# A change to a kernel

A Trainium2 kernel in Tile. Each change is traced through the code before it is run; then its result is given, and at the end why.

## The inputs

From the reference program:

~~~python
kernel_name = 'mk_metaformer_d2_conv_nchw256_5c52e0'
~~~

The reference program's inputs, by name, type and shape:

~~~text
x: float32 [4, 256, 32, 32]
L0_conv_qkv_w: float32 [512, 256]
L0_conv_qkv_b: float32 [512]
L0_conv_proj_w: float32 [256, 256]
L0_conv_proj_b: float32 [256]
L0_conv_pe_w: float32 [256, 1, 3, 3]
L0_conv_pe_b: float32 [256]
L0_conv_g1_w: float32 [128, 256]
L0_conv_g1_b: float32 [128]
L0_conv_g2_w: float32 [1, 128]
L0_conv_g2_b: float32 [1]
L0_ffn_router_w: float32 [8, 256]
L0_ffn_w1: float32 [8, 256, 256]
L0_ffn_b1: float32 [8, 256]
L0_ffn_w2: float32 [8, 256, 256]
L0_ffn_b2: float32 [8, 256]
L1_conv_A_log: float32 [256, 16]
L1_conv_D: float32 [256]
L1_conv_W_delta: float32 [256, 256]
L1_conv_b_delta: float32 [256]
L1_conv_W_B: float32 [256, 16]
L1_conv_W_C: float32 [256, 16]
L1_ffn_Wr: float32 [256, 8]
L1_ffn_br: float32 [8]
L1_ffn_ln_g: float32 [8, 256]
L1_ffn_ln_b: float32 [8, 256]
L1_ffn_W1: float32 [8, 256, 1024]
L1_ffn_b1: float32 [8, 1024]
L1_ffn_W2: float32 [8, 1024, 256]
L1_ffn_b2: float32 [8, 256]
~~~

## The kernel

This version passes the check below. Parts that the changes do not touch are left out, as marked.

~~~python
import math
from contextlib import ExitStack
from itertools import chain
import concourse.bass as bass
import concourse.tile as tile
from concourse import mybir
from concourse.bass import ts
from concourse.masks import make_identity
from concourse._compat import with_exitstack
F32 = mybir.dt.float32
F16 = mybir.dt.float16
BF16 = mybir.dt.bfloat16
# ... lines 13 to 17 left out
PSUM = bass.MemoryType.PSUM
P = 128
B = 4
C = 256
CT = C // P
HW = 32
L = HW * HW
# ... lines 25 to 34 left out
NS = 16
SCALE = KD ** -0.5
T = 256
# ... lines 38 to 41 left out
NUMBERS = 1152
W = C + 2
W0 = C + 3
FIRST, SECOND = (2 * (i + 1) * L // T + E - 1 for i in range(2))
# ... lines 46 to 48 left out
QS = 2.0 ** -10
# ... lines 50 to 57 left out
def metaformer(ctx: ExitStack, tc: tile.TileContext, t: dict, out: bass.AP):
    nc = tc.nc
    cons = ctx.enter_context(tc.tile_pool(name="cons", bufs=1))
    ident = cons.tile([P, P], F32, tag="ident", name="ident")
# ... lines 62 to 72 left out
    def load(pool, name, shape, src=None, eng=None):
        w = pool.tile(shape, F32, tag=name, name=name)
        (eng or nc.scalar).dma_start(w, t[name] if src is None else src)
        return w
    def load_rows(pool, name, cols):
        return load(pool, name, [P, CT, cols], t[name].rearrange("(c p) o -> p c o", p=P))
    def layer_norm_steps(dst, src, eps, room, psum, tag):
        sq = room("ln_sq")
        for h in range(NHALF):
            cols = ts(h, HALF)
# ... lines 83 to 94 left out
        ve, sd, r0, rr, rs = (room(f"ln_{i}") for i in ("ve", "sd", "r0", "rr", "rs"))
# ... lines 96 to 111 left out
    def layer_norm(dst, src, eps, pool, psum, tag):
        for _ in layer_norm_steps(dst, src, eps, lambda n: pool.tile([P, CT, L] if n == "ln_sq" else [P, NT], F32,
                                                                     tag=n, name=n), psum, tag):
            pass
    dram = ctx.enter_context(tc.tile_pool(name="slots", bufs=1, space=bass.MemoryType.DRAM))
# ... lines 117 to 127 left out
    with ExitStack() as st:
        wp = st.enter_context(tc.tile_pool(name="a_w", bufs=1))
# ... lines 130 to 136 left out
        pe_w = load(wp, "pe_w", [P, CT, 9])
        pe_b = load(wp, "pe_b", [P, CT])
        g1b = load(wp, "g1b", [P, 1])
        g2 = load(wp, "g2", [P, 1])
        g2b = load(wp, "g2b", [P, 1])
        nc.vector.tensor_scalar(bqk[:, 0:2], bqk[:, 0:2], QS, None, ALU.mult)
        drop = wp.tile([P, P], BF16, tag="drop", name="drop")
        nc.vector.tensor_scalar(drop, ident, -BIG * QS, None, ALU.mult)
# ... lines 145 to 163 left out
        p2 = st.enter_context(tc.tile_pool(name="a_p2", bufs=2))
# ... lines 165 to 180 left out
        class Group:
            def __init__(self, b, g):
                self.b, self.g = b, g
            def steps(self, pause=False):
# ... lines 185 to 188 left out
                for dst, i in ((self.q, g), (self.k, 2 + g)):
                    for h in range(NHALF):
# ... lines 191 to 195 left out
                        if dst is self.q:
                            nc.scalar.activation(dst[:, ts(h, HALF)], qp, AF.Identity, bias=bqk[:, i : i + 1],
                                                 scale=QS)
# ... lines 199 to 203 left out
                for h in range(NHALF):
                    tp = bank("ktp")
                    for i in range(4):
                        nc.tensor.transpose(tp[:, ts(i, P)], self.k[:, ts(h * 4 + i, P)], ident)
                    yield True
                    nc.scalar.copy(kT[:, ts(h, 4), :].rearrange("p a b -> p (a b)"), tp)
# ... lines 210 to 235 left out
                sd = p2.tile([P, NT, 4], F32, tag="sd", name="sd", bufs=1)
                nc.vector.tensor_tensor(sd, mo[:, 0], mo[:, 0], ALU.mult)
                nc.vector.tensor_tensor(sd, mo[:, 1], sd, ALU.subtract)
                nc.vector.tensor_scalar(sd, sd, 0.0, None, ALU.max)
                root = p2.tile([P, NT, 4], F32, tag="root", name="root", bufs=1)
                nc.vector.tensor_scalar(root.bitcast(I32), sd.bitcast(I32), 0.5, ROOT_BITS, ALU.mult, ALU.add)
                inv = p2.tile([P, NT, 4], F32, tag="inv", name="inv", bufs=1)
                nc.vector.reciprocal(inv, root)
                nc.vector.tensor_tensor(inv, inv, sd, ALU.mult)
                nc.vector.tensor_tensor(sd, root, inv, ALU.add)
                self.small = p2.tile([P, NT, 4], F32, tag="small", name="small")
                nc.vector.tensor_scalar(self.small, mo[:, 1], 100.0 * QS * QS, None, ALU.is_le)
                if pause:
# ... lines 249 to 252 left out
                nc.vector.scalar_tensor_tensor(t0, sd, half_z, mo[:, 0], ALU.mult, ALU.add)
                nc.vector.tensor_scalar(sd, sd, rate, None, ALU.mult)
                nc.vector.tensor_tensor(self.around[:, :, 0, 0, :], t0, sd, ALU.subtract)
                nc.vector.tensor_tensor(self.around[:, :, 1, 0, :], t0, sd, ALU.add)
                for e in range(2):
                    nc.vector.tensor_copy(self.around[:, :, e, 1, :], ends[:, e])
        class Image:
            def __init__(self, b):
                self.b, self.vT = b, [None, None]
            def values(self, g):
                b = self.b
                self.vT[g] = wk.tile([P, NT, P], F32, tag=f"vT{g}", name="vT")
                for r in range(NT // 4):
# ... lines 266 to 273 left out
                    nc.scalar.copy(self.vT[g][:, ts(r, 4), :].rearrange("p n c -> p (n c)"), vp)
                    yield False
            def taps(self, c):
# ... lines 277 to 279 left out
                for k in range(9):
                    nc.gpsimd.tensor_scalar(diag[:, k, :], ident, pe_w[:, c, k : k + 1], None, ALU.mult)
                yield None
                return diag
            def rest(self):
                b = self.b
                vpad = wk.tile([P, CT, HW + 2, HW + 2], F32, tag="vpad", name="vpad")
                nc.gpsimd.memset(vpad, 0.0)
                diag = yield from self.taps(0)
                for c in range(CT):
                    for h in range(NHALF):
# ... lines 291 to 295 left out
                        nc.scalar.activation(vpad[:, c, 1 + 16 * h : 17 + 16 * h, 1 : HW + 1],
                                             vp.rearrange("p (r w) -> p r w", w=HW), AF.Identity,
                                             bias=bv_col[:, c : c + 1])
                        yield False
                for c in range(CT):
                    if c:
                        diag = yield from self.taps(c)
                    for h in range(NHALF):
                        ap_ = bank("ap_")
                        for k in range(9):
                            ky, kx = divmod(k, 3)
                            nc.tensor.matmul(ap_, diag[:, k, :],
                                             vpad[:, c, 16 * h + ky : 16 * h + ky + 16, kx : kx + HW],
# ... lines 309 to 335 left out
        class Half:
            def __init__(self, i, b, g, a, n):
                self.i, self.b, self.g, self.a, self.n = i, b, g, a, n
                self.lane, self.m = i % 2, a * 2 + n
                self.sp, self.s = [], []
            def row(self, r):
                return self.s[r // 2][:, r % 2]
            def count_act(self, r, thr, u):
                junk = p2.tile([P, L], I8, tag="junk_a", name="junk_a", bufs=1)
                nc.scalar.activation(junk, self.row(r), AF.Sign, bias=thr, scale=-1.0, accum_out=u)
# ... lines 346 to 357 left out
            def scores(self, h):
                sp = [wide_ps("sp").rearrange("p (j k) -> p j k", j=2) for _ in range(2)]
# ... lines 360 to 363 left out
            def take(self, e):
                self.s.append(wk.tile([P, 2, L], F32, tag="s", name="s_n", bufs=8))
                for h in range(NHALF):
                    nc.scalar.copy(self.s[e][:, :, ts(h, HALF)], self.sp[h][e])
# ... lines 368 to 399 left out
            def mask(self, after):
                self.drops = []
                for r in range(4):
                    dr = wk.tile([P, L], BF16, tag=f"dr{self.n}{r}", name="dr", bufs=2 - self.n)
                    ins = nc.gpsimd.tensor_scalar(dr, self.row(r), self.last[:, r : r + 1], None, ALU.is_lt)
                    if r == 0 and after is not None:
# ... lines 406 to 437 left out
        class Pair:
            def __init__(self, halves, image):
                self.halves, self.image = halves, image
                self.b, self.g, self.a, self.group = halves[0].b, halves[0].g, halves[0].a, halves[0].group
            def weights(self, mp):
                group = self.group
                self.sT = [wide_ps("sT").rearrange("p (j m q) -> p j m q", j=2, m=2) for _ in range(2)]
# ... lines 445 to 454 left out
            def exps(self):
                self.ex = []
                for e in range(2):
                    self.ex.append(p2.tile([P, 2, 2, 2 * P], F32, tag="ex", name="ex", bufs=3))
                    nc.scalar.activation(self.ex[e], self.sT[e], AF.Exp, scale=SCALE / QS)
# ... lines 460 to 485 left out
        def plan(first, needed, steps, places=range(PLACES)):
            todo.append([first, needed, steps, False, places])
        for b in range(B):
            i = b * PER
            plan((i + 4) * PLACES + 3, i + 8, groups[b, 1].steps())
            plan((i + 8) * PLACES, i + 13, images[b].values(1))
            if b + 1 < B:
                plan((i + 12) * PLACES + 3, i + 16, groups[b + 1, 0].steps())
# ... lines 494 to 497 left out
        def beside(i, place=None):
            place_now[0] = place or 0
            while True:
                ready = [w for w in todo if w[0] <= i * PLACES + (place or 0) and (place is None or place in w[4])]
                w = next((w for w in todo if w[3]), None) or min(ready, key=lambda w: w[1], default=None)
                if w is None:
# ... lines 504 to 506 left out
                except StopIteration:
                    todo.remove(w)
                    if place is None:
                        return
                    w[3] = False
                if w[3] is not False:
                    return
        def due(i):
            while any(w[1] <= i for w in todo):
                beside(i)
# ... lines 517 to 521 left out
        def turn(i):
# ... lines 523 to 530 left out
            beside(i, 0)
# ... lines 532 to 548 left out
            beside(i, 1)
# ... lines 550 to 558 left out
            beside(i, 2)
# ... lines 560 to 573 left out
            beside(i, 3)
# ... lines 575 to 582 left out
            beside(i, 4)
# ... lines 584 to 594 left out
        def normed(b):
            x_in = wide("x_in")
            nc.sync.dma_start(x_in, image(b))
            yield from layer_norm_steps(x[b], x_in, 1e-6, lambda n: wide(n) if n == "ln_sq" else
# ... lines 599 to 612 left out
        def thresholds():
# ... lines 614 to 653 left out
            nc.scalar.activation(rate, zz, AF.Exp, scale=0.5)
# ... lines 655 to 662 left out
        with tc.manual_schedule():
            norms = [normed(b) for b in range(B)]
            gates = [gated(b) for b in range(B)]
            lead = [groups[0, 0].steps(pause=True), images[0].values(0)]
            def beside_norms():
                while lead[0] is not None:
                    went = next(lead[0], "end")
                    if went is None:
                        lead.append(lead.pop(0))
                        if lead[0] is None:
                            return
                    if went == "end":
                        lead[0] = None
                    if went is True:
# ... lines 677 to 683 left out
            for gate in gates:
                for _ in range(3):
                    next(gate, None)
                    beside_norms()
            while lead[0] is not None:
                beside_norms()
            aim, aim_lo, aim_hi, z, half_z, rate, ends = thresholds()
            for _ in lead[1]:
# ... lines 692 to 705 left out
    def attention_by_bits(st):
        wp = st.enter_context(tc.tile_pool(name="a_w", bufs=1))
# ... lines 708 to 713 left out
        bqk = load(wp, "bqk", [P, 4])
        bv_row = load(wp, "bv_row", [1, C])
        bv_col = load(wp, "bv_col", [P, CT])
        bproj = load(wp, "bproj", [P, CT])
        pe_w = load(wp, "pe_w", [P, CT, 9])
        pe_b = load(wp, "pe_b", [P, CT])
        g1b = load(wp, "g1b", [P, 1])
        g2 = load(wp, "g2", [P, 1])
        g2b = load(wp, "g2b", [P, 1])
        diag = wp.tile([P, CT, 9, P], F32, tag="diag", name="diag")
        for c in range(CT):
            for k in range(9):
                nc.gpsimd.tensor_scalar(diag[:, c, k, :], ident, pe_w[:, c, k : k + 1], None, ALU.mult)
# ... lines 727 to 733 left out
        p2 = st.enter_context(tc.tile_pool(name="a_p2", bufs=2))
        with tc.For_i(0, B, 1) as b:
            nc.sync.dma_start(xb, t["x"][bass.ds(b, 1)].rearrange("o (c p) n -> p (o c) n", p=P))
            layer_norm(xn, xb, 1e-6, wk, ps1, "m")
            vpad = wk.tile([P, CT, HW + 2, HW + 2], F32, tag="vpad", name="vpad")
            nc.gpsimd.memset(vpad, 0.0)
            for c in range(CT):
                for h in range(NHALF):
# ... lines 742 to 745 left out
                    nc.scalar.activation(
                        vpad[:, c, 1 + 16 * h : 17 + 16 * h, 1 : HW + 1],
                        vp.rearrange("p (r w) -> p r w", w=HW), AF.Identity, bias=bv_col[:, c : c + 1])
            vT = wk.tile([P, NT, C], F32, tag="vT", name="vT")
            for n in range(NT):
# ... lines 751 to 754 left out
                nc.scalar.copy(vT[:, n, :], vp)
            oT = wk.tile([P, NT, C], F32, tag="oT", name="oT")
            for g in range(2):
# ... lines 758 to 766 left out
                for j in range(4):
# ... lines 768 to 770 left out
                    for n in range(NT):
# ... lines 772 to 776 left out
                        nc.scalar.copy(s_n, sp)
# ... lines 778 to 805 left out
                    for n in range(NT):
# ... lines 807 to 810 left out
                        nc.scalar.activation(pr, s[n], AF.Exp, bias=top[:, one], scale=SCALE)
# ... lines 812 to 822 left out
                        for h in range(NHALF):
                            tp = ps1.tile([P, 4, P], F32, tag="tp", name="tp")
                            for i in range(4):
                                nc.tensor.transpose(tp[:, i, :], pr[:, ts(h * 4 + i, P)], ident)
                            nc.scalar.copy(pT[:, ts(h, 4), :], tp)
# ... lines 828 to 835 left out
            for c in range(CT):
                for h in range(NHALF):
                    ap_ = ps1.tile([P, HALF], F32, tag="m", name="ap_")
                    for k in range(9):
                        ky, kx = divmod(k, 3)
                        nc.tensor.matmul(ap_, diag[:, c, k, :],
                                         vpad[:, c, 16 * h + ky : 16 * h + ky + 16, kx : kx + HW],
                                         start=(k == 0), stop=False)
                    for i in range(4):
                        nc.tensor.matmul(ap_[:, ts(i, P)], oT[:, h * 4 + i, ts(c, P)], ident,
# ... lines 846 to 859 left out
    with tc.tile_pool(name="g_ps", bufs=1, space=PSUM) as pool_p, tc.tile_pool(name="g_sb", bufs=1) as pool_s:
# ... lines 861 to 871 left out
    rw1 = load(cons, "rw1", [P, CT, E], t["wr1"].rearrange("(c p) o -> p c o", p=P))
    brs = load(cons, "brs", [P, E], t["br1"][0].partition_broadcast(P))
    rw0 = load(cons, "rw0", [P, CT, E], t["rw0"].rearrange("(c p) o -> p c o", p=P))
# ... lines 875 to 877 left out
    slot = kept("slot", [2, NT], I32)
# ... lines 879 to 886 left out
    before = kept("before", [P])
# ... lines 888 to 905 left out
    class Tiles:
        def __init__(self, name, size):
            self.size = size
            self.expert = kept(f"{name}_expert", [size])
            self.which = rt.tile([1, 2, size], I32, tag=f"{name}_which", name=f"{name}_which")
        def fill(self, room, tiles, begun):
            ends, leap = room([E]), room([E])
            past, use, block = room([self.size, E]), room([self.size, E]), room([self.size])
# ... lines 914 to 929 left out
        def fill_in_phases(self, room, upto, psum, tag):
            V = PHASES * E
            both, ends, base, leap, past = (room([V]) for _ in range(5))
            pair, over = room([2]), room([1])
# ... lines 934 to 952 left out
            for _ in range(PHASES - 1):
# ... lines 954 to 957 left out
            for k in range(2):
                nc.tensor.matmul(rows[:, k], pair[:, k : k + 1].to_broadcast([P, P]), ident, start=True, stop=True)
# ... lines 960 to 963 left out
    def route(b, layer, tok, slot, space, psum, tag, keep_hots=None, keep_rank=None):
        used = 0
        def room(shape):
            nonlocal used
            size = math.prod(shape)
# ... lines 969 to 973 left out
        eq, hot1, hot2 = room([NT, E]), *(keep_hots or (room([NT, E]), room([NT, E])))
        red, m1, m2 = room([NT]), room([NT]), room([NT])
# ... lines 976 to 981 left out
        if layer == 0:
            nc.vector.tensor_reduce(m1, lg1, AX.X, ALU.max)
            nc.vector.tensor_tensor(lg1, lg1, m1.unsqueeze(2).to_broadcast(wide), ALU.subtract)
            nc.scalar.activation(lg1, lg1, AF.Exp)
# ... lines 986 to 1006 left out
        else:
            nc.vector.tensor_tensor(m2, m2, m1, ALU.subtract)
            nc.scalar.activation(m2, m2, AF.Exp)
        both, tote, keep, cum = room([NT, E]), room([E, NT]), room([E, NT]), room([E, NT])
# ... lines 1011 to 1019 left out
        place, pick, slotf = room([E, NT]), room([NT, E]), room([NT])
# ... lines 1021 to 1029 left out
        nc.vector.tensor_tensor_scan(cum.rearrange("p e n -> p (e n)"), keep.rearrange("p e n -> p (e n)"),
                                     tote.rearrange("p e n -> p (e n)"), 0.0, ALU.mult, ALU.add)
        nc.vector.tensor_tensor(place, place, cum, ALU.add)
        nc.vector.tensor_tensor(place, place, tote, ALU.subtract)
        rank = place if keep_rank is None else keep_rank
        nc.vector.tensor_tensor(rank, place, count.unsqueeze(2).to_broadcast([P, E, NT]), ALU.add)
        nc.vector.tensor_tensor(place, rank, region.unsqueeze(2).to_broadcast([P, E, NT]), ALU.add)
        nc.vector.tensor_tensor(count, count, cum[:, :, NT - 1], ALU.add)
# ... lines 1038 to 1047 left out
        more, tiles, left = room([E, BLOCKS]), room([E]), room([E])
        counts = count.unsqueeze(2).to_broadcast([P, E, BLOCKS])
        limits = marks.unsqueeze(1).to_broadcast([P, E, BLOCKS])
        if layer == 0:
# ... lines 1052 to 1054 left out
            if b == B - 1:
                every.fill_in_phases(room, tiles0, psum, tag)
        elif b == B - 2:
            nc.vector.tensor_tensor(more, counts, limits, ALU.is_ge)
            nc.vector.tensor_reduce(tiles, more, AX.X, ALU.add)
            ends = early.fill(room, tiles, done)
# ... lines 1061 to 1065 left out
        else:
# ... lines 1067 to 1070 left out
            ends = late.fill(room, tiles, done)
            nc.vector.tensor_scalar(extra, ends[0:1, E - 1 : E], USUAL - EARLY + 0.5, None, ALU.is_gt)
    def norm(b, layer, tok, pool, psum, tag, raw_tag, d):
        rw = (rw0, rw1)[layer]
        for h in range(NHALF):
            cols = ts(h, HALF)
            mean = psum.tile([P, HALF], F32, tag=tag, name="nm_mean")
            for c in range(CT):
                nc.tensor.matmul(mean, mean_w, x[b][:, c, cols], start=(c == 0), stop=(c == CT - 1))
            yield
            for c in range(CT):
                nc.vector.tensor_tensor(d[:, c, cols], x[b][:, c, cols], mean, ALU.subtract)
            yield
        var = pool.tile([P, NT], F32, tag="nm_var", name="nm_var")
        for r in range(NT // 2):
            tp = psum.tile([P, 2, C], F32, tag=tag, name="nm_tp")
            raw = psum.tile([P, HALF], F32, tag=raw_tag, name="raw")[:, : 2 * E].rearrange("p (n e) -> p n e", e=E)
            for i in range(2):
                n = 2 * r + i
                for c in range(CT):
                    nc.tensor.transpose(tp[:, i, ts(c, P)], d[:, c, ts(n, P)], ident)
# ... lines 1092 to 1095 left out
            nc.scalar.copy(tok[:, ts(r, 2), :C], tp)
            for i in range(2):
                n = 2 * r + i
                nc.scalar.activation(tp[:, i], tp[:, i], AF.Square, scale=C ** -0.5, accum_out=var[:, n : n + 1])
            yield
        ve, sd, r0, s1, s2 = (pool.tile([P, NT], F32, tag=f"nm_{i}", name=f"nm_{i}")
                              for i in ("ve", "sd", "r0", "s1", "s2"))
        def rsqrt(dst):
            yield
            nc.scalar.activation(sd, ve, AF.Sqrt)
            yield
            nc.vector.reciprocal(r0, sd)
            nc.vector.tensor_tensor(sd, r0, r0, ALU.mult)
            nc.vector.tensor_tensor(sd, sd, ve, ALU.mult)
            nc.vector.tensor_scalar(sd, sd, -0.5, 1.5, ALU.mult, ALU.add)
            nc.vector.tensor_tensor(dst, r0, sd, ALU.mult)
        nc.vector.tensor_scalar(ve, var, 1e-5, None, ALU.add)
        yield from rsqrt(s1)
# ... lines 1114 to 1124 left out
        yield from rsqrt(s2)
# ... lines 1126 to 1128 left out
            nc.scalar.mul(tok[:, n, :C], tok[:, n, :C], s2[:, n : n + 1])
        yield
    of_scans = ExitStack()
    sd = of_scans.enter_context(tc.tile_pool(name="s_d", bufs=2))
    sw = of_scans.enter_context(tc.tile_pool(name="s_c", bufs=1))
    bc_dram = ctx.enter_context(tc.tile_pool(name="s_dram", bufs=2, space=bass.MemoryType.DRAM))
    wd = load_rows(sw, "wd", C)
# ... lines 1136 to 1141 stand in the diff
            self.delta = sd.tile([P, CT, L], F32, tag="delta", name="delta")
            self.dx = sd.tile([P, CT, L], F32, tag="dx", name="dx")
            self.bc = bc_dram.tile([2 * NS, L], F32, tag="bc_d", name="bc_d")
        def steps(self, room, psum, tag):
            b = self.b
            xm = room("xm", [CT, L])
            sq = room("ln_sq", [CT, L])
            for h in range(NHALF):
                cols = ts(h, HALF)
                mean = psum.tile([P, HALF], F32, tag=tag, name="ln_mean")
                for c in range(CT):
                    nc.tensor.matmul(mean, mean_w, x[b][:, c, cols], start=(c == 0), stop=(c == CT - 1))
                yield
                for c in range(CT):
                    nc.vector.tensor_tensor(xm[:, c, cols], x[b][:, c, cols], mean, ALU.subtract)
                    nc.scalar.activation(sq[:, c, cols], xm[:, c, cols], AF.Square)
                yield
            ve, r0, rr, rs = (room(f"ln_{i}", [NT]) for i in ("ve", "r0", "rr", "rs"))
            for h in range(NHALF):
                var = psum.tile([P, HALF], F32, tag=tag, name="ln_var")[:, : NT // NHALF]
                for i in range(NT // NHALF):
                    n = h * (NT // NHALF) + i
                    for c in range(CT):
                        nc.tensor.matmul(var[:, i : i + 1], sq[:, c, ts(n, P)], mean_w[:, 0:1],
                                         start=(c == 0), stop=(c == CT - 1))
                yield
# ... lines 1168 to 1173 stand in the diff
                nc.vector.scalar_tensor_tensor(rr, rr, -0.5, ve, ALU.mult, ALU.mult)
                nc.vector.scalar_tensor_tensor(dst, rr, 1.5, src, ALU.add, ALU.mult)
            yield
            yield
            for h in range(NHALF):
                rb = psum.tile([P, HALF], F32, tag=tag, name="ln_rb")
                for i in range(HALF // P):
                    n = h * (HALF // P) + i
                    nc.tensor.matmul(rb[:, ts(i, P)], rs[:, n : n + 1].to_broadcast([P, P]), ident,
# ... lines 1183 to 1187 left out
            bc = room("sp", [CT, L])[: 2 * NS, 0]
            for h in range(NHALF):
                bp = psum.tile([P, HALF], F32, tag=tag, name="bp")[: 2 * NS]
                for k in range(CT):
                    nc.tensor.matmul(bp, wbc[:, k, :], xm[:, k, ts(h, HALF)],
                                     start=(k == 0), stop=(k == CT - 1))
                yield
                nc.scalar.copy(bc[:, ts(h, HALF)], bp)
                if h == NHALF - 1:
                    nc.sync.dma_start(self.bc, bc)
                yield
            parts = [(c, ts(h, HALF)) for c in range(CT) for h in range(NHALF)]
            v = room("sp", [CT, L])
            def lost(c, cols):
# ... lines 1202 to 1221 stand in the diff
                dx = self.dx[:, c, cols]
                nc.vector.tensor_tensor(dx, dx, v[:, c, cols], ALU.add)
                nc.vector.tensor_tensor(self.delta[:, c, cols], self.delta[:, c, cols], dx, ALU.add)
                yield
                yield
                nc.vector.tensor_tensor(dx, self.delta[:, c, cols], xm[:, c, cols], ALU.mult)
                nc.vector.scalar_tensor_tensor(x[b][:, c, cols], xm[:, c, cols], dsk[:, c : c + 1],
                                               x[b][:, c, cols], ALU.mult, ALU.add)
                yield
                yield
    def located(b, hots, rank, room):
        add, far = room([E, NT]), room([E, NT])
        pick, at = room([NT, E]), room([NT])
# ... lines 1235 to 1247 left out
    def fetched(b, y, halves):
        upto = (FIRST, SECOND, NTILE)[min(b, PHASES - 1)]
# ... lines 1250 to 1259 left out
    def completed(b, h, y, psum, tag):
        for c in range(CT):
            op = psum.tile([P, HALF], F32, tag=tag, name="op")
            for i in range(4):
                ins = nc.tensor.transpose(op[:, ts(i, P)], y[:, i, ts(c, P)], ident)
                if i == 0 and anchor[0] is not None:
                    tc.add_manual_dep(ins.ins, anchor[0].ins.name,
                                      mybir.DependencyInfo(mybir.DependencyClass.NoSync,
                                                           mybir.DependencyReason.DATA))
            yield
            xs = x[b][:, c, ts(h, HALF)]
            nc.vector.tensor_tensor(xs, op, xs, ALU.add)
            yield
# ... lines 1273 to 1278 stand in the diff
        b2 = wp.tile([P, E, C], F32, tag="b2_0", name="b2_0")
        nc.sync.dma_start(b2, t["b2_0"].rearrange("e d -> (e d)").partition_broadcast(P).rearrange(
            "p (e d) -> p e d", e=E))
        pw = st.enter_context(tc.tile_pool(name="m0_e", bufs=4))
        hots0, rank0 = [], []
        with ExitStack() as sr:
            pr = sr.enter_context(tc.tile_pool(name="r0_w", bufs=1))
            pd = sr.enter_context(tc.tile_pool(name="r0_b", bufs=2))
            ps_n = sr.enter_context(tc.tile_pool(name="r0_ps", bufs=3, space=PSUM))
            tokens = [pr.tile([P, NT, W0], F32, tag=f"tok{b}", name=f"tok{b}") for b in range(B)]
            scattered = nc.alloc_semaphore("scattered")
            for b in range(B):
# ... lines 1291 to 1294 left out
                for _ in norm(b, 0, tokens[b], pd, ps_n, "t", "t", d):
                    pass
                numbers = pr.tile([P, 1408], F32, tag="numbers", name="numbers")
                for _ in route(b, 0, tokens[b], here, numbers, ps_n, "t", hots0[b], rank0[b]):
# ... lines 1299 to 1309 left out
        ps_n = st.enter_context(tc.tile_pool(name="m0_ps_n", bufs=3, space=PSUM))
# ... lines 1311 to 1313 left out
        class Tile0:
            def __init__(self, i):
                self.i = i
# ... lines 1317 to 1320 left out
            def load(self):
                block = self.register(1, E * BLOCKS, [mybir.EngineType.SP])
                self.xs = pb.tile([P, T // P, W0], F32, tag="xs", name="xs", bufs=6)
                nc.sync.dma_start(self.xs, blocks_x[bass.ds(block, 1)].rearrange("o p a c -> p (o a) c"))
                e = self.register(0, E - 1, [mybir.EngineType.SP])
                self.w1 = pw.tile([P, CT, C], F32, tag="w1", name="w1")
                nc.sync.dma_start(self.w1, t["w1_0"][bass.ds(e, 1)].rearrange("o (c p) f -> p (o c) f", p=P))
                self.w2 = pw.tile([P, CT, C], F32, tag="w2", name="w2")
                nc.sync.dma_start(self.w2, t["w2_0"][bass.ds(e, 1)].rearrange("o (c p) f -> p (o c) f", p=P))
            def turned(self):
                tp = ps1.tile([P, CT, T], F32, tag="tp", name="tp")
                for a in range(T // P):
                    for c in range(CT):
                        nc.tensor.transpose(tp[:, c, ts(a, P)], self.xs[:, a, ts(c, P)], ident)
# ... lines 1335 to 1372 left out
        with tc.If(more_tiles > 0):
            for i in range(USUAL, NTILE):
                one_tile = Tile0(i)
                for step in ("load", "turned", "small", "hidden", "result", "store"):
                    getattr(one_tile, step)()
        preps = [Prep(0)]
        def room(name, shape):
            tag = "d" if name in ("xm", "ln_sq") else name
            return pb.tile([P, *shape], F32, tag=tag, name=name, bufs=1 if name == "sp" else None)
# ... lines 1382 to 1395 stand in the diff
                getattr(one_tile, step)()
# ... lines 1397 to 1403 stand in the diff
                pass
    anchor[0] = None
    nc.vector.memset(count, 0.0)
    nc.vector.memset(done, 0.0)
    def scatter(b):
        for n in range(NT):
# ... lines 1410 to 1412 left out
                    in_=tok[:, n], in_offset=None)
                yield
    with ExitStack() as st:
        wp = st.enter_context(tc.tile_pool(name="s_w", bufs=1))
        p1 = st.enter_context(tc.tile_pool(name="s_p1", bufs=1))
        p2 = st.enter_context(tc.tile_pool(name="s_p2", bufs=2))
# ... lines 1419 to 1449 stand in the diff
                self.da_c = p2.tile([P, L], F32, tag="da_c", name="da_c", bufs=3)
                nc.scalar.activation(grid(self.da_c), cols_flipped(self.prep.delta[:, self.c]), AF.Exp,
                                     scale=self.decay)
            def products(self, cum):
                nc.scalar.activation(self.prod[:, :HW, :], grid(cum), AF.Exp, scale=self.decay)
            def decays(self):
# ... lines 1456 to 1461 stand in the diff
            def add(self, view, eye=None, first=False, last=False):
                if first:
                    self.hp = [ps_h.tile([P, HALF], F32, tag="hp", name="hp") for h in range(NHALF)]
                for h in range(NHALF):
                    nc.tensor.matmul(self.hp[h], ident if eye is None else eye, view[:, ts(h, HW // NHALF), :],
                                     start=first, stop=last)
            def forth(self):
                rows = self.h0[:, 1 : HW + 1, :]
                nc.vector.tensor_tensor_scan(rows.rearrange("p r w -> p (r w)"), self.da, self.uu[:, 0], 0.0,
                                             ALU.mult, ALU.add)
                self.add(rows, eye=twice, first=True)
                self.gap = p2.tile([P, HW], F32, tag="gap", name="gap")
                nc.gpsimd.tensor_tensor(self.gap, self.h0[:, 2:, HW - 1], self.h0[:, :HW, HW - 1], ALU.subtract)
            def back(self):
                hs = p2.tile([P, L], F32, tag="h", name="h", bufs=3)
                nc.vector.tensor_tensor_scan(hs[:, ::-1], self.da[:, ::-1], self.uu[:, 0][:, ::-1], 0.0,
                                             ALU.mult, ALU.add)
                self.add(grid(hs))
            def come_in(self):
                self.come = p2.tile([P, HW], F32, tag="come", name="come")
                nc.vector.tensor_tensor_scan(self.come[:, ::-1], self.prod[:, HW:0:-1, HW - 1],
                                             self.gap[:, ::-1], 0.0, ALU.mult, ALU.add)
            def third(self):
                nc.gpsimd.tensor_tensor(grid(self.da_c), self.prod[:, :HW, :],
                                        self.come.unsqueeze(2).to_broadcast([P, HW, HW]), ALU.mult)
                self.add(grid(self.da_c), last=True)
            def columns(self):
                hs = p2.tile([P, L], F32, tag="h", name="h", bufs=3)
                nc.vector.tensor_tensor_scan(hs, self.da_c, self.uu[:, 1], 0.0, ALU.mult, ALU.add)
                half = HW // NHALF
                for h in range(NHALF):
                    nc.tensor.matmul(cols_flipped(self.hp[h]), ident, grid(hs)[:, :, ts(h, half)],
                                     start=False, stop=False)
            def output(self, y):
                for h in range(NHALF):
                    yc = p2.tile([P, HALF], F32, tag="yc", name="yc", bufs=4)
                    nc.vector.tensor_tensor(yc, self.hp[h], self.cb[:, ts(h, HALF)], ALU.mult)
                    nc.tensor.matmul(y[:, ts(h, HALF)], ident, yc, start=(self.s == 0), stop=(self.s == NS - 1))
            def finish(self, y):
                if self.s == NS - 1:
                    xs = x[self.b][:, self.c]
                    nc.vector.scalar_tensor_tensor(xs, y, 0.25, xs, ALU.mult, ALU.add)
        order = [(b, c, s) for b in range(B) for c in range(CT) for s in range(NS)]
        scans, steps, ys, cum = [], [], [], None
        def room(name, shape):
            return p1.tile([P, *shape], F32, tag=name, name=name)
        sending = iter(())
        def completing():
            yield
            for b in range(2, B):
                for h in range(NHALF):
                    y = room("numbers", [NUMBERS])[:, : 4 * C].rearrange("p (i c) -> p i c", c=C)
                    yield from fetched(b, {h: y}, (h,))
                    yield from pause(2)
                    yield from completed(b, h, y, ps_m, "hp")
        complete = completing()
        BEHIND = 8
        def routed(b):
            nonlocal sending
            yield from norm(b, 1, tok, p1, ps_m, "hp", "hp", p1.tile([P, CT, L], F32, tag="xm", name="nm_d"))
            yield from route(b, 1, tok, slot, p1.tile([P, NUMBERS], F32, tag="numbers", name="numbers"), ps_m, "hp")
            sending = scatter(b)
        def turn(k):
            nonlocal steps, cum
            if k > 1:
                scans[k - 2].finish(ys[k - 2])
            for step in steps:
                next(step, None)
            next(complete, None)
            if 0 <= k + 2 < len(order):
                b, c, s = order[k + 2]
                scans.append(Scan(preps[b], k + 2, c, s))
# ... lines 1534 to 1538 left out
            if 0 <= k + 1 < len(order):
                scans[k + 1].products(cum)
            if 0 <= k < len(order):
                b, c, s = order[k]
                if c == 0 and s == 0:
                    for left in (*steps, sending):
                        assert next(left, "end") == "end"
                    steps = []
                    if b + 1 < B:
                        preps.append(Prep(b + 1))
                if b > 0 and c * NS + s == 1:
                    steps.append(routed(b - 1))
                if b + 1 < B and c * NS + s == (BEHIND if b > 0 else 0):
                    steps.append(preps[b + 1].steps(room, ps_m, "hp"))
# ... lines 1553 to 1559 left out
            if k == NS * CT:
                assert next(complete, "end") == "end"
            if k > 0:
                scans[k - 1].output(ys[k - 1])
            if 0 <= k < len(order):
                scans[k].come_in()
                for step in steps:
                    next(step, None)
# ... lines 1568 to 1573 stand in the diff
                scans[k].columns()
        with tc.manual_schedule():
            for k in range(-2, len(order) + 1):
                turn(k)
            scans[-1].finish(ys[-1])
    of_scans.close()
    with ExitStack() as st:
        of_tiles = st.enter_context(ExitStack())
        pb = of_tiles.enter_context(tc.tile_pool(name="m1_b", bufs=2))
        blocks = slots_x.rearrange("(k a p) c -> k p a c", a=T // P, p=P)
        class Tile:
            def __init__(self, tiles, i, tag="xs", bufs=4):
                self.tiles, self.i = tiles, i
                self.xs = pb.tile([P, T // P, W], F32, tag=tag, name=tag, bufs=bufs)
# ... lines 1588 to 1594 left out
            def weights(self):
# ... lines 1596 to 1607 left out
                nc.sync.dma_start(self.b2, t["b2_1"][bass.ds(e, 1)].rearrange("o d -> (o d)").partition_broadcast(P))
            def inputs(self, ps_t):
                tp = ps_t.tile([P, CT, T], F32, tag="tp", name="tp")
                for a in range(T // P):
                    for c in range(CT):
                        nc.tensor.transpose(tp[:, c, ts(a, P)], self.xs[:, a, ts(c, P)], ident)
# ... lines 1614 to 1641 left out
        with ExitStack() as sa:
# ... lines 1643 to 1657 left out
            routing = chain(norm(b, 1, tok, pa, psa, "t", "raw", pa.tile([P, CT, L], F32, tag="nm_d", name="nm_d")),
                            route(b, 1, tok, slot, pa.tile([P, NUMBERS], F32, tag="numbers", name="numbers"), psa, "t"), scatter(b))
            for i in range(EARLY):
# ... lines 1661 to 1663 left out
                for _ in range(6):
# ... lines 1665 to 1678 left out
        with ExitStack() as sc:
# ... lines 1680 to 1686 left out
            for b in range(B):
                for h in range(NHALF):
                    y = ys[b * NHALF + h]
                    op = [ps_o.tile([P, 4, P], F32, tag=f"op{c}", name="op") for c in range(CT)]
                    for i in range(4):
# ... lines 1692 to 1695 left out
                        for c in range(CT):
                            nc.tensor.transpose(op[c][:, i], y[:, i, C + c * P : C + (c + 1) * P], ident)
# ... lines 1698 to 1701 left out
def _layout(i):
# ... lines 1703 to 1706 left out
    def cols(v):
# ... lines 1708 to 1718 left out
    a["bqk"] = cols(bqk.reshape(4 * P))
    a["wv"] = w[:, 2 * KD :].reshape(C, C).T
    a["bv_row"] = bias[:, 2 * KD :].reshape(1, C)
    a["bv_col"] = cols(bias[:, 2 * KD :].reshape(C))
    a["wproj"] = i["L0_conv_proj_w"].T
    a["bproj"] = cols(i["L0_conv_proj_b"])
    a["pe_w"] = i["L0_conv_pe_w"].reshape(CT, P, 9).transpose(1, 0, 2)
    a["pe_b"] = cols(i["L0_conv_pe_b"])
# ... lines 1727 to 1732 left out
    a["b1_0"] = cols(i["L0_ffn_b1"])
    a["w2_0"] = i["L0_ffn_w2"]
    a["b2_0"] = i["L0_ffn_b2"]
    a["a_log"] = i["L1_conv_A_log"].reshape(CT, P, NS).transpose(1, 0, 2)
    a["dskip"] = cols(i["L1_conv_D"])
    a["wd"] = i["L1_conv_W_delta"]
    a["bd"] = cols(i["L1_conv_b_delta"])
# ... lines 1740 to 1742 left out
    a["ln_g1"] = cols(i["L1_ffn_ln_g"])
    a["ln_b1"] = cols(i["L1_ffn_ln_b"])
    a["w1_1"] = i["L1_ffn_W1"]
    a["b1_1"] = cols(i["L1_ffn_b1"])
# ... lines 1747 to 1749 left out
def kernel(**inputs):
    import concourse.bacc as _bacc
    from concourse.bass_utils import run_bass_kernel_spmd as _run
# ... lines 1753 to 1761 left out
    return r.results[0]["out_0"].reshape(B, C, HW, HW)
~~~

## The check

Each version is built for the chip and then run in the instruction-level simulator with its race detector on. The run must end, and the outputs must be finite and agree with the reference within bounds. A version can fail by a data race, a semaphore race, a deadlock, NaN or inf, wrong values, a read of memory that it has not written, or a refusal by the build. The simulator fills memory that was never written with NaN and refuses most reads of bytes that still belong to an earlier tile. Tile gives a tile its slot at its first write; tiles of one tag take their slots in the order in which the code first writes them, while other ready work may be reordered; a deadlock over slots is found when the kernel is built. The race detector takes semaphore waits and drains, with what follows from them, as order. Queue order serves between TensorE's matmuls and transposes, except in the row-tile case below; on another engine it does not order a compute instruction's write after an earlier compute instruction's read, whatever the distance. It also counts as data races, when nothing orders them, two engines on one PSUM bank and 32-partition quadrant, reads included; two matmuls from different row tiles of one tiling mode into one bank and quadrant; and two Pool instructions in which different Q7 cores both read or both write the same 16 partitions, the cores being counted from each operand's start partition. A wait on an engine's compute instruction covers its earlier compute instructions. Most reads of SBUF or PSUM bytes last written under another tensor's name are refused, padding included.

## Change 1, to the kernel above

~~~diff
--- before.py
+++ after.py
@@ -1136,6 +1136,23 @@
     wbc = load_rows(sw, "wbc", 2 * NS)
     bd = load(sw, "bd", [P, CT])
     dsk = load(sw, "dskip", [P, CT])
+    am = load(sw, "a_log", [P, CT, NS])
+    nc.scalar.activation(am, am, AF.Exp)
+    nc.vector.tensor_scalar(am, am, -1.0, None, ALU.mult)
+    twice = sw.tile([P, P], F32, tag="twice", name="twice")
+    nc.vector.tensor_scalar(twice, ident, 2.0, None, ALU.mult)
+    inner = sw.tile([P, L], F32, tag="inner", name="inner")
+    nc.vector.memset(inner, 1.0)
+    nc.vector.memset(inner.rearrange("p (r w) -> p r w", w=HW)[:, :, 0:1], 0.0)
+    h0s = [sw.tile([P, HW + 2, HW], F32, tag=f"h0_{i}", name=f"h0_{i}") for i in range(2)]
+    prods = [sw.tile([P, HW + 1, HW], F32, tag=f"prod{i}", name=f"prod{i}") for i in range(2)]
+    for i in range(2):
+        nc.vector.memset(h0s[i][:, 0 :: HW + 1, :], 0.0)
+        nc.vector.memset(prods[i][:, HW, :], 0.0)
+    def cols_flipped(a):
+        return a.rearrange("p (r w) -> p w r", w=HW)[:, ::-1, :]
+    def grid(a):
+        return a.rearrange("p (r w) -> p r w", w=HW)
     class Prep:
         def __init__(self, b):
             self.b = b
@@ -1168,6 +1185,7 @@
                 nc.vector.tensor_scalar(ve[:, ts(h, NT // NHALF)], var, 1e-6, None, ALU.add)
                 if h == 0:
                     yield
+            yield
             nc.vector.tensor_scalar(r0.bitcast(I32), ve.bitcast(I32), -0.5, RSQRT_BITS, ALU.mult, ALU.add)
             for src, dst in ((r0, rs), (rs, r0), (r0, rs)):
                 nc.vector.tensor_tensor(rr, src, src, ALU.mult)
@@ -1202,20 +1220,19 @@
                 back = self.dx[:, c, cols]
                 nc.vector.tensor_scalar(back, v[:, c, cols], 1.0, 1.0, ALU.add, ALU.subtract)
                 nc.vector.tensor_tensor(back, v[:, c, cols], back, ALU.subtract)
-            for c, cols in parts:
+            for i, (c, cols) in enumerate(parts):
                 zp = psum.tile([P, HALF], F32, tag=tag, name="zp")
                 for k in range(CT):
                     nc.tensor.matmul(zp, wd[:, k, ts(c, P)], xm[:, k, cols], start=(k == 0), stop=(k == CT - 1))
+                if i:
+                    lost(*parts[i - 1])
                 yield
                 nc.scalar.activation(self.delta[:, c, cols], zp, AF.Relu, bias=bd[:, c : c + 1])
                 nc.scalar.activation(v[:, c, cols], zp, AF.Abs, bias=bd[:, c : c + 1])
+                nc.scalar.activation(v[:, c, cols], v[:, c, cols], AF.Exp, scale=-1.0)
                 yield
-            nc.scalar.activation(v, v, AF.Exp, scale=-1.0)
-            yield
-            yield
-            for part in parts:
-                lost(*part)
-                yield
+            lost(*parts[-1])
+            yield
             nc.scalar.activation(v, v, AF.Ln, bias=1.0)
             yield
             for c, cols in parts:
@@ -1273,6 +1290,19 @@
     def pause(times):
         for _ in range(times):
             yield
+    class Lead:
+        def steps(self, prep):
+            held = sd.tile([P, CT, L], F32, tag="delta", name="held")
+            self.bb, self.cum = held[:, 0], held[:, 1]
+            self.uu = sd.tile([P, CT, L], F32, tag="dx", name="lead_uu")
+            nc.sync.dma_start(self.bb, prep.bc[0].partition_broadcast(P))
+            nc.vector.tensor_tensor_scan(self.cum, inner, prep.delta[:, 0], 0.0, ALU.mult, ALU.add)
+            yield
+            nc.gpsimd.tensor_tensor(self.uu[:, 0], prep.dx[:, 0], self.bb, ALU.mult)
+            yield
+            nc.scalar.copy(grid(self.uu[:, 1]), cols_flipped(self.uu[:, 0]))
+            yield
+    lead = Lead()
     with ExitStack() as st:
         wp = st.enter_context(tc.tile_pool(name="m0_w", bufs=1))
         b1 = load(wp, "b1_0", [P, E, CT])
@@ -1382,14 +1412,14 @@
         def whole(b):
             y = [pb.tile([P, 4, C], F32, tag=f"y{h}", name="y", bufs=1) for h in range(NHALF)]
             yield from fetched(b, y, range(NHALF))
-            yield from pause(8)
+            yield from pause(24)
             for h in range(NHALF):
                 yield from completed(b, h, y[h], ps_n, "t")
         def places():
             for b in range(B):
                 yield from located(b, hots0[b], rank0[b], lambda shape: pb.tile(
                     [P, *shape], F32, tag=f"at{len(shape)}", name="at", bufs=4))
-        beside = [(2, places()), (FIRST, chain(whole(0), preps[0].steps(room, ps_n, "t"))), (SECOND, whole(1))]
+        beside = [(2, places()), (FIRST, chain(whole(0), preps[0].steps(room, ps_n, "t"), lead.steps(preps[0]))), (SECOND, whole(1))]
         for i in range(USUAL):
             one_tile = Tile0(i)
             for step in ("load", "small", "turned", "hidden", "result", "store"):
@@ -1397,7 +1427,7 @@
             anchor[0] = one_tile.last
             for first_tile, steps in beside:
                 if i >= first_tile - 1:
-                    for _ in range(4):
+                    for _ in range(6):
                         next(steps, None)
         for _, steps in beside:
             for _ in steps:
@@ -1419,31 +1449,15 @@
         ps_m = ps_h = st.enter_context(tc.tile_pool(name="s_ps_h", bufs=4, space=PSUM))
         ps_y = st.enter_context(tc.tile_pool(name="s_ps_y", bufs=1, space=PSUM))
         ps_d = st.enter_context(tc.tile_pool(name="s_ps_d", bufs=1, space=PSUM))
-        am = load(wp, "a_log", [P, CT, NS])
-        nc.scalar.activation(am, am, AF.Exp)
-        nc.vector.tensor_scalar(am, am, -1.0, None, ALU.mult)
-        twice = wp.tile([P, P], F32, tag="twice", name="twice")
-        nc.vector.tensor_scalar(twice, ident, 2.0, None, ALU.mult)
-        inner = wp.tile([P, L], F32, tag="inner", name="inner")
-        nc.vector.memset(inner, 1.0)
-        nc.vector.memset(inner.rearrange("p (r w) -> p r w", w=HW)[:, :, 0:1], 0.0)
-        h0s = [wp.tile([P, HW + 2, HW], F32, tag=f"h0_{i}", name=f"h0_{i}") for i in range(2)]
-        prods = [wp.tile([P, HW + 1, HW], F32, tag=f"prod{i}", name=f"prod{i}") for i in range(2)]
-        for i in range(2):
-            nc.vector.memset(h0s[i][:, 0 :: HW + 1, :], 0.0)
-            nc.vector.memset(prods[i][:, HW, :], 0.0)
-        def cols_flipped(a):
-            return a.rearrange("p (r w) -> p w r", w=HW)[:, ::-1, :]
-        def grid(a):
-            return a.rearrange("p (r w) -> p r w", w=HW)
         class Scan:
             def __init__(self, prep, k, c, s):
-                self.prep, self.b, self.c, self.s = prep, prep.b, c, s
+                self.prep, self.b, self.k, self.c, self.s = prep, prep.b, k, c, s
                 self.h0, self.prod = h0s[k % 2], prods[k % 2]
                 self.decay = am[:, c, s : s + 1]
             def rows(self):
-                self.bb = p2.tile([P, L], F32, tag="bb", name="bb")
-                nc.sync.dma_start(self.bb, self.prep.bc[self.s].partition_broadcast(P))
+                if self.k:
+                    self.bb = p2.tile([P, L], F32, tag="bb", name="bb")
+                    nc.sync.dma_start(self.bb, self.prep.bc[self.s].partition_broadcast(P))
                 self.cb = p2.tile([P, L], F32, tag="cb", name="cb", bufs=3)
                 nc.sync.dma_start(self.cb, self.prep.bc[NS + self.s].partition_broadcast(P))
             def column_decays(self):
@@ -1456,6 +1470,9 @@
                 self.da = ps_d.tile([P, L], F32, tag="da", name="da")
                 nc.scalar.activation(self.da, self.prep.delta[:, self.c], AF.Exp, scale=self.decay)
             def inputs(self):
+                if not self.k:
+                    self.uu = lead.uu
+                    return
                 self.uu = p2.tile([P, 2, L], F32, tag="uu", name="uu")
                 nc.gpsimd.tensor_tensor(self.uu[:, 0], self.prep.dx[:, self.c], self.bb, ALU.mult)
                 nc.scalar.copy(grid(self.uu[:, 1]), cols_flipped(self.uu[:, 0]))
@@ -1568,6 +1585,9 @@
                 next(complete, None)
             if 0 <= k + 2 < len(order) and order[k + 2][2] == 0:
                 b, c, _ = order[k + 2]
+                if k < 0:
+                    cum = lead.cum
+                    return
                 cum = p1.tile([P, L], F32, tag="cum", name="cum", bufs=2)
                 nc.vector.tensor_tensor_scan(cum, inner, preps[b].delta[:, c], 0.0, ALU.mult, ALU.add)
             if 0 <= k < len(order):
~~~

### Trace

1. Hunks in order.
 - Setup moves from pool `wp` ("s_w") to `sw` ("s_c"): `am`, `twice`, `inner`, `h0s`, `prods`, `cols_flipped`, `grid`.
 - `Prep.steps`: one `yield` is added before the Newton steps.
 - `Prep.steps`: `lost` is interleaved one part behind the `zp` matmuls, and `Exp` is done per part on `v`.
 - New class `Lead`: `held` takes tag "delta" of pool `sd`, `uu` takes tag "dx" of `sd`, plus one DMA, one scan, one Pool multiply and one ACT copy.
 - `whole`: pause 8 becomes 24. `beside` chains `lead.steps(preps[0])` after `preps[0].steps`, and takes 6 steps per tile instead of 4.
 - `Scan`: `k` is kept; scan 0 skips its `bb` load and takes `lead.uu`.
 - `turn`: at k = -2, `cum = lead.cum` instead of a new "cum" tile.

2. Moved setup. `am` is loaded, exponentiated and negated under its own name before any `Scan`. `inner` gets 1.0 everywhere, then 0.0 in column 0 of each row. Both writes come before the scan in `Lead.steps`. The edge rows of `h0s` and row HW of `prods` are zeroed as before. All reads stay under the same tile names, and `sw` stays open until `of_scans.close()`, after the scans. The extra bytes per partition are 4096 (`inner`) + 2·4352 (`h0s`) + 2·4224 (`prods`) + 512 (`twice`) + 128 (`am`) = 21888, now live during the first expert phase. The pools of that phase are partly left out, so no total can be formed.

3. Interleaved `lost`. Does a part's `lost` read `v` before its `Exp`? For i = 1, `lost(*parts[0])` follows the trip of part 0, in which `Abs` and then `Exp` wrote that slice of `v`. For i = 3 it handles part 2; `lost(*parts[-1])` handles part 3 after the loop. Every part is covered once, and `Ln` over all of `v` comes after that last call. `lost` writes only `self.dx`, so `Ln` overwrites nothing still needed once Tile's write-after-read waits are in place. Values are unchanged.

4. `Lead` operands. The Pool multiply takes `prep.dx[:, 0]`, `self.bb` and `self.uu[:, 0]`, all SBUF; the Trainium skill bars GpSimd from PSUM only, and none of these is PSUM. The scan writes `held[:, 1]`, the DMA writes `held[:, 0]`, and the copy writes `uu[:, 1]`. The flip and grid views match those in `Scan.inputs` ([P, 1024] slices). Both halves of `held` and of `uu` are written before they are read, under those names. `prep.bc[0]` is row 0, which is what scan 0 (s = 0) would load. The values agree.

5. Slots of tag "dx". Pool `sd` has `bufs=2`. `preps[0].dx` takes one slot and `lead.uu` the second. `Prep(1).dx` is third and needs `lead.uu` to be released. The last reader of `lead.uu` is scan 0's `forth`, `back` or `columns`, the last of which is in turn k = 0. `Prep(1).dx` is first written in the `lost` of part 0, many steps later. This tag closes.

6. Slots of tag "delta". `preps[0].delta` is first written in `preps[0].steps`, `held` in `lead.steps`, which is chained after it. The two slots are then full. `Prep(1).delta`, appended at turn 0, is the third tile. Which of the first two is released, and when?
 - `preps[0].delta` is read by `nc.scalar.activation(self.da, self.prep.delta[:, self.c], ...)` and `column_decays` for all 32 scans of image 0, so up to about turn 30.
 - `held` holds `cum`. It is read by `nc.scalar.activation(self.prod[:, :HW, :], grid(cum), AF.Exp, ...)`, called as `scans[k + 1].products(cum)`. `cum` is rebound only where `order[k + 2][2] == 0`: at k = -2, then at k = 14. In turn 14 `products` precedes the rebinding, so the reads run from scan 0 (turn -1) to scan 15 (turn 14).
 So the earliest release of either slot needs the `products` of turn 14.

7. When is `Prep(1).delta` first written? `steps.append(preps[b + 1].steps(...))` for b = 0 fires at `c * NS + s == 0`, turn 0. Each turn has two printed passes, `for step in steps: next(step, None)` at its start and again after `come_in`. Call 1 falls in turn 0, calls 2 and 3 in turn 1, calls 2k and 2k+1 in turn k, at the latest.
 Yields ahead of the write: the means give 4; the variances give 2 + 1; the added one, 1; two bare ones, 2; `bc` gives 4. The `rb` loop is partly left out (five lines). With two per trip it gives 4, for 18 in all; the first `zp` yield is the 19th. The `Relu` into `self.delta` then runs in call 20, at the start of turn 10.

8. Could the left-out yields move the write past turn 14? That would need call 30, ten more than counted. A bound comes from the unchanged code: for b > 0 the generator starts at turn offset 8 and must be finished by `assert next(left, "end") == "end"` at the next image. Two calls a turn give 1 + 2·23 + 1 = 48 calls. The old generator has 4 + 3 + 2 + 4 + 8 + 2 + 4 + 1 + 16 = 44 printed yields, so at most 4 are unseen, exactly the two per trip assumed. If left-out lines in `turn` make further calls, the write only comes earlier. Turn 10 therefore stands as the latest place on two calls a turn.

9. Consequence. The loop runs under `tc.manual_schedule()`, so code order is kept. The `Relu` of turn 10 is a ScalarE instruction and needs a "delta" slot. That slot is freed only by the `products` activations of turns 10 to 14, also ScalarE, which stand behind it. The Trainium skill (PSUM page) calls ScalarE's queue strict FIFO. The first waits for the later ones and the later ones cannot pass it: a cycle.
 Could the other slot serve? `preps[0].delta` is read by the `da` exponentials of later scans, also behind on ScalarE. Neither slot can come free.
 Before the change `cum` for scan 0 lived in `p1` under tag "cum", and the second "delta" slot was empty when `Prep(1)` began; this is what the change takes away.

10. Remaining places. `cum` in `p1` has `bufs=2` and now loses one user, so it closes. `if k < 0: return` leaves `turn` early; at k = -2, apart from the new "cum" tile and its scan, which `lead.cum` replaces, only `if 0 <= k < len(order)` parts are printed after it, which would not run anyway. Scan 0's `rows` still loads `cb`. The 6-step and 24-pause changes only shift where the helpers' instructions stand; the final `for _ in steps` exhausts them, so `lead` is complete before turn -2.

11. Weighing. The cycle over the two "delta" slots follows from printed lines on every schedule that keeps code order, and the build finds it. A space refusal from step 2 cannot be formed and remains only possible. The forecast is a deadlock at the first write of `Prep(1).delta`, with `held` still owed to `products` of scans 11 to 15.

Verdict before the run: it deadlocks (chance of passing: 6 in 100).

### Result

The version deadlocked.

~~~text
DeadlockException: Deadlock detected!
Tile delta_24964 (needed by I-25462, InstActivation from kernel.py::1230) is waiting for a slot of tag 'delta' (without tag= or offset=, a tile's tag is its name) of pool 's_d' (bufs=2); all of that tag's slots are held by delta_22735, held_24581.
Tile cb_25516 (needed by I-25517, InstDMACopy from kernel.py::1462) is waiting for a slot of tag 'cb' (without tag= or offset=, a tile's tag is its name) of pool 's_p2' (bufs=3); all of that tag's slots are held by cb_25370, cb_25419, cb_25470.
If the tiles on a line above must be live at the same time, raise bufs= for their tag or give some of them another tag.
  line 1779, in kernel: with tile.TileContext(nc) as tc:
~~~

## Trying a fix

Steps 6 to 9 found it: delta_24964, needed by I-25462 (`Relu`, line 1230), waits while preps[0]'s delta_22735 and `Lead`'s held_24581 fill tag 'delta', bufs=2. The cb_25516 wait, I-25517, is likely a consequence. `cum` must leave `held` early; recomputing it in `p1` needs no new tag.

~~~diff
--- before.py
+++ after.py
@@ -1584,9 +1584,8 @@
                     next(step, None)
                 next(complete, None)
-            if 0 <= k + 2 < len(order) and order[k + 2][2] == 0:
+            if k == -2:
+                cum = lead.cum
+            elif k == -1 or (k + 2 < len(order) and order[k + 2][2] == 0):
                 b, c, _ = order[k + 2]
-                if k < 0:
-                    cum = lead.cum
-                    return
                 cum = p1.tile([P, L], F32, tag="cum", name="cum", bufs=2)
                 nc.vector.tensor_tensor_scan(cum, inner, preps[b].delta[:, c], 0.0, ALU.mult, ALU.add)
~~~

Scan 0's `products` in turn -1 becomes the last reader of `held`; the scan then fills a `p1` tile with the same values before scan 1's `products` in turn 0. `Prep(1).delta`, due about turn 10, finds a free slot. Tag "cum" returns to its two tiles for image 0, as before the change, so no space is added. The remaining risk is a race or value fault in the moved code that the deadlock hid, which seems small. Chance of passing: 88 in 100.

The patched version passed the check.

The run confirms that moving `cum` out of `held` after scan 0's `products` removes the cycle, and that the values hold; the patched version was not run on a chip. The patch cures the fault for the check. It gives up part of the change: `lead.cum` serves scan 0 alone, and the same running sum is computed a second time in turn -1. Calling the `cb` wait likely a consequence fits the pass.

## Why change 1 failed

A tile of a full tag waits for the last reader of a holder; where that reader stands later on the same in-order engine, code order is kept there and no other slot comes free, neither can go. The Trainium skill gives ScalarE's strict FIFO, and the code gives the two slots and, through `tc.manual_schedule()`, the order. Before the change, `cum` had its own tag in `p1`, so image 1 found a "delta" slot free.

On a chip. The build stops while the instructions are being ordered, so no program exists and nothing reaches a chip.

The trace in hindsight. The forecast was right. Steps 6 and 9 decided it: step 6 names the two holders and step 9 the blocked `Relu`.

The recount agrees: 18 yields before the first `zp`, the write in call 20, 44 old printed yields against 48 calls, and 21888 bytes. The ids fit too: `I-25462` lies 498 after `delta_24964`, and the `cb` tiles are 46 to 51 apart, so about ten turns.

Steps 7 and 8 rest partly on left-out lines, for the `rb` yields and for the number of passes in a turn; the result settles that the write comes before `held` is freed. Step 11 therefore goes too far where it says that the cycle follows from printed lines. Step 2's doubt over space did not stop the build first. The patched version keeps the moved setup and passed.

To carry over. When a change parks a long-lived value in a spare slot of a shared tag, find its last reader and the next tile of that tag. If that reader can run only after that tile's first write, because it stands later on the same in-order engine where code order is kept, as under `tc.manual_schedule()`, or depends on the write through other waits, and no other slot comes free, the two wait on each other.
